# A change to a kernel

A Trainium2 kernel in raw Bass for eight cores. Each change is traced through the code before it is run; then its result is given, and at the end why.

## The inputs

From the reference program:

~~~python
kernel_name = 'mk_adj_seq_d4_adj_r2_3fea8d'
~~~

The reference program's inputs, by name, type and shape, before any split over the cores:

~~~text
x: float32 [8, 1024, 256]
adj: int32 [8, 1024, 1024]
L0_gnn_ln1_g: float32 [256]
L0_gnn_ln1_b: float32 [256]
L0_gnn_ln2_g: float32 [256]
L0_gnn_ln2_b: float32 [256]
L0_gnn_wq: float32 [256, 256]
L0_gnn_bq: float32 [256]
L0_gnn_wk: float32 [256, 256]
L0_gnn_bk: float32 [256]
L0_gnn_wv: float32 [256, 256]
L0_gnn_bv: float32 [256]
L0_gnn_wo: float32 [256, 256]
L0_gnn_bo: float32 [256]
L0_gnn_w1: float32 [256, 1024]
L0_gnn_b1: float32 [1024]
L0_gnn_w2: float32 [1024, 256]
L0_gnn_b2: float32 [256]
L1_gnn_W: float32 [512, 256]
L1_gnn_b: float32 [256]
L1_gnn_gamma: float32 [256]
L1_gnn_beta: float32 [256]
L2_gnn_Wq: float32 [256, 256]
L2_gnn_Wk: float32 [256, 256]
L2_gnn_Wv: float32 [256, 256]
L2_gnn_Wo: float32 [256, 256]
L2_gnn_bo: float32 [256]
L2_gnn_gamma: float32 [256]
L2_gnn_beta: float32 [256]
L3_gnn_Wq: float32 [2, 128, 256]
L3_gnn_bq: float32 [2, 128]
L3_gnn_Wk: float32 [2, 128, 256]
L3_gnn_bk: float32 [2, 128]
L3_gnn_Wc: float32 [2, 256, 256]
L3_gnn_ln_g: float32 [2, 256]
L3_gnn_ln_b: float32 [2, 256]
~~~

## The kernel

This version passes the check below. Parts that the changes do not touch are left out, as marked.

~~~python
import concourse.bass as bass
from concourse import mybir
from contextlib import ExitStack
F32 = mybir.dt.float32
F32R = mybir.dt.float32r
I32 = mybir.dt.int32
ALU = mybir.AluOpType
ACT = mybir.ActivationFunctionType
P = 128
D = 256
DC = D // P
BIG = 1.0e30
EPS = 1.0e-5
TURNED_BEFORE = 6
DV = D + 2
class Preload:
    def __init__(self, nc, ctx, N, w1, w2, w_fold, w_dir, gamma, beta, b1, b2):
        self.mask = ctx.enter_context(nc.sbuf_tensor("mask", [P, N // P, N], F32))
# ... lines 19 to 24 left out
        self.col = ctx.enter_context(nc.sbuf_tensor("mlp_col", [P, 2, DC], F32))
# ... lines 26 to 43 left out
class FirstNorm:
    def __init__(self, nc, ctx, x, z, tiles):
        def sb(name, shape):
            return ctx.enter_context(nc.sbuf_tensor(f"first_{name}", shape, F32))
        self.x, self.z, self.tiles = x, z, tiles
        self.stats, self.mean_var, self.c = sb("stats", [P, tiles, 6]), sb("mean_var", [P, tiles, 2]), sb("c", [P, 4, tiles])
        self.stats_part, self.stats_done, self.c_part, self.c_done, self.z_done = (
            nc.alloc_semaphore(name=f"first_{n}") for n in ("stats_part", "stats_done", "c_part", "c_done", "z_done"))
    def statistics(self, dve, t):
        dve.bn_stats(self.stats[:, t, :], self.x[:, t, :]).then_inc(self.stats_part, 1)
    def aggregate(self, dve):
        dve.wait_ge(self.stats_part, self.tiles)
        for t in range(self.tiles):
            dve.bn_aggr(self.mean_var[:, t, :], self.stats[:, t, :]).then_inc(self.stats_done, 1)
    def constants(self, pool, small):
        half, minus, eps = (small[:, k:k + 1].to_broadcast([P, self.tiles]) for k in range(3))
        pool.wait_ge(self.stats_done, self.tiles)
        pool.tensor_tensor(self.c[:, 0, :], self.mean_var[:, :, 1], eps, ALU.add).then_inc(self.c_part, 1)
        pool.wait_ge(self.c_part, 1)
        pool.tensor_tensor(self.c[:, 1, :], self.c[:, 0, :], half, ALU.pow).then_inc(self.c_part, 1)
        pool.wait_ge(self.c_part, 2)
        pool.tensor_tensor(self.c[:, 3, :], self.mean_var[:, :, 0], self.c[:, 1, :], ALU.mult).then_inc(self.c_part, 1)
        pool.wait_ge(self.c_part, 3)
        pool.tensor_tensor(self.c[:, 2, :], self.c[:, 3, :], minus, ALU.mult).then_inc(self.c_done, 1)
# ... lines 68 to 71 left out
class AttentionWeights:
    def __init__(self, nc, ctx, tag, wq, wk, wv, wo, bq, bk, bo, gamma, beta, score_scale, preload=None):
        def sb(name, shape, dt=F32):
            return ctx.enter_context(nc.sbuf_tensor(f"{tag}_{name}", shape, dt))
        self.folded = wo is not None
        self.sources, self.bq, self.bk, self.bo, self.gamma, self.beta = [wq, wk, wv] + [wo] * self.folded, bq, bk, bo, gamma, beta
        self.score_scale = score_scale
        self.preload = preload
        self.raw = preload.w_fold if preload else [sb(f"w_raw{i}", [P, DC, w.shape[1]]) for i, w in enumerate(self.sources)]
        QW = D if self.folded else P
        self.wq, self.wv = ([sb(f"{n}_{part}", [P, DC, w], F32R) for part in ("hi", "lo")] for n, w in (("wq", QW), ("wv", D)))
# ... lines 83 to 87 left out
            self.wk = [sb(f"wk_{part}", [P, DC, P], F32R) for part in ("hi", "lo")]
# ... lines 89 to 103 left out
    def fold(self, pe, j, m, banks):
# ... lines 105 to 109 left out
    def vector(self, dve, piece, banks=None):
        if piece == 0:
            dve.wait_ge(self.w_in, 16 * self.loads)
            if self.folded:
                for j in range(2):
                    dve.wait_ge(self.w_ps, j + 1)
                    dve.tensor_scalar(self.w_fold[j][:], banks[j][:].rearrange("p (c n) -> p c n", c=DC),
                                      self.score_scale if j == 0 else 1.0, None, ALU.mult).then_inc(self.w_part, 1)
            else:
                dve.tensor_scalar(self.raw[0][:], self.raw[0][:], self.score_scale, None, ALU.mult).then_inc(self.w_part, 1)
                dve.tensor_scalar(self.bqk[:, 0:1], self.bqk[:, 0:1], self.score_scale, None, ALU.mult).then_inc(self.w_part, 1)
        else:
            pairs = ([(self.w_fold[0], self.wq), (self.w_fold[1], self.wv)] if self.folded else
                     [(self.raw[0], self.wq), (self.raw[1], self.wk), (self.raw[2], self.wv)])
            full, (hi, lo) = pairs[piece - 1]
            dve.wait_ge(self.w_part, 2 * piece)
            dve.tensor_copy(hi[:], full[:]).then_inc(self.w_part, 1)
            dve.wait_ge(self.w_part, 2 * piece + 1)
            dve.tensor_tensor(lo[:], full[:], hi[:].bitcast(F32), ALU.subtract).then_inc(self.w_part, 1)
def attention_layers(nc, consts, direction, x_in, x_other, out, stored, mask, xT, qT, v, weights, N):
    T = N // P
    HALF = 512
    L = len(weights)
    RING = 3
    QC = [DC if w.folded else 1 for w in weights]
    order = []
    for w, qc in zip(weights, QC):
        q0, q1 = ([("Q", h, m) for m in range(qc)] for h in range(2))
        k0, k1 = ([("K", h, 0)] * (not w.folded) for h in range(2))
        order.append([("X", 0), ("X", 1), ("X", 2)] + q0 + k0 + [("V", 0), ("V", 1), ("X", 3), ("V", 2)] + k1 + q1 + [("V", 3)])
    order[0] = [("V", 1), ("X", 3), ("V", 2), ("Q", 1, 0), ("Q", 1, 1), ("V", 3)]
    base = [sum(len(o) for o in order[:l]) for l in range(L + 1)]
# ... lines 142 to 146 left out
    with nc.cleanup_on_exit(), ExitStack() as ctx:
        def sb(name, shape, dt=F32):
            return ctx.enter_context(nc.sbuf_tensor(f"att_{name}", shape, dt))
        def pb(name, shape):
            return ctx.enter_context(nc.psum_tensor(f"att_{name}", shape, F32))
        def sem(name):
            return nc.alloc_semaphore(name=f"att_{name}")
        ident, small = consts
        xT_hi, xT_lo = xT
# ... lines 156 to 167 stand in the diff
        ln_c = [sb(f"ln_c{j}", [P, 4]) for j in range(2)]
        ps_s = [pb("ps_s1", [P, N])]
        ps_p = pb("ps_p", [P, HALF])
        ps_o = pb("ps_o", [P, HALF])
        ps_s.insert(0, pb("ps_s0", [P, N]))
        ps_t = pb("ps_t", [P, N])
# ... lines 174 to 184 stand in the diff
        G = L * T
        @block.sync
        def _(sp):
            direction.sync(sp)
            sp.wait_ge(direction.new_done, T)
            for w in weights[1:]:
                w.sync(sp)
            out_t = out[0].rearrange("(t p) d -> t p d", p=P)
            for t in range(T):
                if t < T - 1:
                    sp.wait_ge(new_done, normed_by(G - T + t))
                else:
                    sp.wait_ge(last_done, L)
                sp.dma_start(out_t[t], xs[L % 2][:, t, :]).then_inc(stored, 16)
# ... lines 199 to 210 stand in the diff
                if g >= 2:
                    pool.wait_ge(normed, normed_by(g - 2))
                    if g % T == 1:
                        pool.wait_ge(last_done, g // T)
                pool.tensor_tensor(c[:, 0:1], mv[:, 1:2], small[:, 2:3], ALU.add).then_inc(rstd_part, 1)
                pool.wait_ge(rstd_part, 3 * g + 1)
                pool.tensor_tensor(c[:, 1:2], c[:, 0:1], small[:, 0:1], ALU.pow).then_inc(rstd_part, 1)
                pool.wait_ge(rstd_part, 3 * g + 2)
                pool.tensor_tensor(c[:, 3:4], mv[:, 0:1], c[:, 1:2], ALU.mult).then_inc(rstd_part, 1)
                pool.wait_ge(rstd_part, 3 * g + 3)
                pool.tensor_tensor(c[:, 2:3], c[:, 3:4], small[:, 1:2], ALU.mult).then_inc(rstd_done, 1)
            def affine(g):
                l, t = divmod(g, T)
                w, new = weights[l], xs[(l + 1) % 2][:, t, :]
                pool.wait_ge(normed, normed_by(g))
                pool.tensor_tensor(new, new, w.gamma_row[:], ALU.mult).then_inc(new_part, 1)
                pool.wait_ge(new_part, normed_by(g))
                pool.tensor_tensor(new, new, w.beta_row[:], ALU.add).then_inc(new_done, 1)
            direction.gpsimd(pool)
            for l, w in enumerate(weights):
                if w.folded:
# ... lines 232 to 241 stand in the diff
        @block.scalar
        def _(act):
            def high(l, i):
                kind, n, w = order[l][i], base[l] + i, weights[l]
                act.wait_ge(proj_full, n + 1)
                ps = bank(l, i)
                j, bias = kind[1], 0.0
                s = slice(j * HALF, (j + 1) * HALF)
                if kind[0] == "X":
                    dst, src = xT_hi[:, :, 2 * j * P:(2 * j + 2) * P], ps.rearrange("p (c n) -> p c n", c=DC)
                elif kind[0] == "Q":
                    dst, src, bias = qT_hi[:, kind[2], s], ps, 0.0 if w.folded else w.bqk[:, 0:1]
                elif kind[0] == "K":
                    dst, src, bias = kT[l][0][:, 0, s], ps, w.bqk[:, 1:2]
                else:
# ... lines 257 to 273 stand in the diff
                act.activation(xs[(l + 1) % 2][:, t, :], y[g % 2][:], ACT.Identity, bias=ln_c[g % 2][:, 2:3],
                               scale=ln_c[g % 2][:, 1:2]).then_inc(normed, 1)
            direction.scalar(act)
            for l in range(L):
# ... lines 278 to 287 stand in the diff
                        high(l + 1, g - end + EARLY)
        @block.tensor
        def _(pe):
            def three(out, l_hi, l_lo, r_hi, r_lo, n, last):
                pe.matmul(out, l_hi, r_hi, start=(n == 0), stop=False)
                pe.matmul(out, l_hi, r_lo, start=False, stop=False)
                return pe.matmul(out, l_lo, r_hi, start=False, stop=(n == last))
            def fill(l, i):
                kind, n, w, j = order[l][i], base[l] + i, weights[l], order[l][i][1]
                ps = bank(l, i)
                if n >= RING:
                    pe.wait_ge(proj_lo, n - RING + 1)
# ... lines 300 to 306 stand in the diff
                        pe.wait_ge(new_done, normed_by((l - 1) * T + 2 * j + 1))
                        if j == T // 2 - 1:
                            pe.wait_ge(last_done, l)
                    else:
                        pe.wait_ge(direction.new_done, T)
                    for c in range(DC):
                        for r in range(2):
                            mm = pe.transpose(ps[:, (2 * c + r) * P:(2 * c + r + 1) * P],
                                              xs[l % 2][:, 2 * j + r, c * P:(c + 1) * P], ident[:])
                elif kind[0] == "V":
                    if 2 * j >= TURNED_BEFORE or l > 0:
                        pe.wait_ge(proj_lo, place(l, ("X", j)))
                    for r in range(2):
                        ts = slice((2 * j + r) * P, (2 * j + r + 1) * P)
                        for c in range(DC):
                            mm = three(ps[:, r * D:(r + 1) * D], xT_hi[:, c, ts], xT_lo[:, c, ts], w.wv[0][:, c, :],
                                       w.wv[1][:, c, :], c, DC - 1)
                else:
                    if not w.folded:
                        pe.wait_ge(w.w_part, w.steps)
                    if 4 * j + 2 >= TURNED_BEFORE or l > 0:
                        pe.wait_ge(proj_lo, place(l, ("X", 2 * j + 1)))
                    matrix = w.wq if kind[0] == "Q" else w.wk
                    ws = slice(kind[2] * P, (kind[2] + 1) * P)
                    for c in range(DC):
                        mm = three(ps, matrix[0][:, c, ws], matrix[1][:, c, ws], xT_hi[:, c, s], xT_lo[:, c, s], c, DC - 1)
                mm.then_inc(proj_full, 1)
            def scores(g):
                l, t = divmod(g, T)
                if t == 0:
                    pe.wait_ge(proj_lo, max(place(l, kind) for kind in (("X",), ("K",), ("Q", 0))))
                if g >= 2:
                    pe.wait_ge(bias_used, g - 1)
                q = slice(t * P, (t + 1) * P)
                for h in range(2):
                    ks = slice(h * HALF, (h + 1) * HALF)
                    for c in range(QC[l]):
                        mm = three(ps_s[g % 2][:, ks], qT_hi[:, c, q], qT_lo[:, c, q], kT[l][0][:, c, ks], kT[l][1][:, c, ks],
                                   c, QC[l] - 1)
                mm.then_inc(score_full, 1)
# ... lines 347 to 371 stand in the diff
            for l in range(L):
                first, end = l * T, (l + 1) * T
                for i in range(EARLY if l else 0, len(order[l]) - 1):
                    fill(l, i)
                scores(first)
                fill(l, len(order[l]) - 1)
                scores(first + 1)
                turn(first)
                for g in range(first, end):
                    if g + 2 < end:
                        scores(g + 2)
                    if g + 1 < end:
                        turn(g + 1)
                    if g >= end - EARLY and l + 1 < L:
                        fill(l + 1, g - end + EARLY)
                    weigh(g)
# ... lines 388 to 396 stand in the diff
                dve.wait_ge(proj_hi, n + 1)
                ps = bank(l, i)
                j, bias = kind[1], None
                s = slice(j * HALF, (j + 1) * HALF)
                if kind[0] == "X":
                    s = slice(2 * j * P, (2 * j + 2) * P)
                    dst, src, hi = xT_lo[:, :, s], ps.rearrange("p (c n) -> p c n", c=DC), xT_hi[:, :, s]
                elif kind[0] == "Q":
                    dst, src, hi = qT_lo[:, kind[2], s], ps, qT_hi[:, kind[2], s]
                    bias = None if w.folded else w.bqk[:, 0:1]
                elif kind[0] == "K":
                    dst, src, hi, bias = kT[l][1][:, 0, s], ps, kT[l][0][:, 0, s], w.bqk[:, 1:2]
                else:
                    s = slice(2 * j, 2 * j + 2)
                    dst, src, hi = v_lo[:, s, 0:D], ps.rearrange("p (t n) -> p t n", n=D), v_hi[:, s, 0:D]
                if bias is None:
                    dve.tensor_tensor(dst, src, hi.bitcast(F32), ALU.subtract).then_inc(proj_lo, 1)
                else:
                    dve.scalar_tensor_tensor(dst, src, bias, hi.bitcast(F32), ALU.add, ALU.subtract).then_inc(proj_lo, 1)
# ... lines 416 to 451 stand in the diff
                dve.wait_ge(stats_part, g + 1)
                dve.bn_aggr(mean_var[g % 2][:], stats[:]).then_inc(stats_done, 1)
            def norm_last(l):
                g = (l + 1) * T - 1
                w, row, new = weights[l], y[g % 2], xs[(l + 1) % 2][:, T - 1, :]
                dve.wait_ge(stats_done, g + 1)
                dve.scalar_tensor_tensor(row[:], row[:], mean_var[g % 2][:, 0:1], w.gamma_row[:], ALU.subtract, ALU.mult)\
                   .then_inc(last_part, 1)
                if l + 1 < L:
                    low(l + 1, EARLY)
                dve.wait_ge(last_part, l + 1)
                dve.wait_ge(rstd_part, 3 * g + 2)
                dve.scalar_tensor_tensor(new, row[:], ln_c[g % 2][:, 1:2], w.beta_row[:], ALU.mult, ALU.add).then_inc(last_done, 1)
            for l in range(L):
                first, end = l * T, (l + 1) * T
                for i in range(EARLY + 1 if l else 0, len(order[l]) - 1):
                    low(l, i)
                shift(first)
                low(l, len(order[l]) - 1)
                shift(first + 1)
                p_low(first)
                for g in range(first, end):
                    if g + 2 < end:
# ... lines 475 to 485 stand in the diff
                    if g == end - 2 and l + 1 < L:
                        low(l + 1, 0)
                    if l == 0 and g < weights[1].pieces:
                        for w in weights[1:]:
                            w.vector(dve, g)
# ... lines 491 to 497 stand in the diff
class Direction:
    def __init__(self, sync, gpsimd, scalar, tensor, vector, out_full, out_read, proj_lo, new_done, tiles):
        self.sync, self.gpsimd, self.scalar, self.tensor, self.vector = sync, gpsimd, scalar, tensor, vector
        self.out_full, self.out_read, self.proj_lo, self.new_done, self.tiles = out_full, out_read, proj_lo, new_done, tiles
def direction_layer(nc, tag, consts, started, nextT, nextQ, nextV, following, x_tok, x_new, adj, mask, adjT, w_parts, bias, gamma, beta, N):
    T = N // P
    XB, YB = T // 2, T
    NP = XB + YB
    RING = 4
    HALF = 512
    NEXT = TURNED_BEFORE // 2
    with ExitStack() as ctx:
        def sb(name, shape, dt=F32):
            return ctx.enter_context(nc.sbuf_tensor(f"{tag}_{name}", shape, dt))
        def pb(name, shape):
            return ctx.enter_context(nc.psum_tensor(f"{tag}_{name}", shape, F32))
# ... lines 514 to 517 left out
        ident, small = consts
        kind_const = sb("kind_const", [P, 2])
        xT_hi, xT_lo = nextQ
        y_hi, y_lo = sb("y_hi", [P, T, 2, DV], F32R), sb("y_lo", [P, T, 2, DV], F32R)
        off = [sb(f"off{j}", [P, T, P]) for j in range(2)]
        adj_sb = [sb(f"adj_sb{j}", [P, T, P], I32) for j in range(2)]
        kind1 = [sb(f"kind1_{j}", [P, T, P], F32R) for j in range(2)]
        kind2 = [sb(f"kind2_{j}", [P, T, P], F32R) for j in range(2)]
        cnt, inv = sb("cnt", [P, 2, 1]), sb("inv", [P, 2, 1])
        mean1, mean12, y = sb("mean1", [P, D]), sb("mean12", [P, D]), sb("y", [P, D])
        stats, mean_var, ln_c = sb("stats", [P, 6]), sb("mean_var", [P, 2]), sb("ln_c", [P, 4])
        ps_o = [pb("ps_o1", [P, 2, HALF])]
        ring = [pb(f"ring{i}", [P, HALF]) for i in range(RING)]
        ps_o.insert(0, pb("ps_o0", [P, 2, HALF]))
        mlp = started.mlp
        names = ("rows_in kind_const_made ones_made proj_full proj_hi proj_lo kind1_made kind2_part kind2_made out_full out_read "
                 "fin_part stats_done rstd_part rstd_done normed new_part new_done mask_made")
        (rows_in, kind_const_made, ones_made, proj_full, proj_hi, proj_lo, kind1_made, kind2_part, kind2_made, out_full, out_read,
         fin_part, stats_done, rstd_part, rstd_done, normed, new_part, new_done, mask_made) = (sem(n) for n in names.split())
# ... lines 537 to 551 left out
        def sync(sp):
# ... lines 553 to 558 left out
            sp.wait_ge(mlp.out_full, T)
# ... lines 560 to 562 left out
            sp.dma_start(mask[:, EARLY_MASKS:T, :].bitcast(I32), adj_t[:, EARLY_MASKS:T, :]).then_inc(mask_in, 16)
# ... lines 564 to 567 left out
        def gpsimd(pool):
            started.gpsimd(pool)
            pool.wait_ge(rows_in, 16 * 3)
            for t in range(T):
                pool.wait_ge(stats_done, t + 1)
                pool.tensor_tensor(ln_c[:, 0:1], mean_var[:, 1:2], small[:, 2:3], ALU.add).then_inc(rstd_part, 1)
                pool.wait_ge(rstd_part, 3 * t + 1)
                pool.tensor_tensor(ln_c[:, 1:2], ln_c[:, 0:1], small[:, 0:1], ALU.pow).then_inc(rstd_part, 1)
                pool.wait_ge(rstd_part, 3 * t + 2)
                pool.tensor_tensor(ln_c[:, 3:4], mean_var[:, 0:1], ln_c[:, 1:2], ALU.mult).then_inc(rstd_part, 1)
                pool.wait_ge(rstd_part, 3 * t + 3)
                pool.tensor_tensor(ln_c[:, 2:3], ln_c[:, 3:4], small[:, 1:2], ALU.mult).then_inc(rstd_done, 1)
                if t < T - 1:
                    pool.wait_ge(normed, t + 1)
                    pool.tensor_tensor(x_new[:, t, :], x_new[:, t, :], gamma_row[:], ALU.mult).then_inc(new_part, 1)
                    pool.wait_ge(new_part, t + 1)
                    pool.tensor_tensor(x_new[:, t, :], x_new[:, t, :], beta_row[:], ALU.add).then_inc(new_done, 1)
        def scalar(act):
            def high(n):
                ps, hi, _ = parts_of(n)
                act.wait_ge(proj_full, n + 1)
                act.activation(hi, ps, ACT.Identity).then_inc(proj_hi, 1)
            def make_kind2(t):
# ... lines 591 to 596 left out
                if t >= 2:
                    act.wait_ge(out_full, t - 1)
                act.activation(kind2[j][:], off[j][:], ACT.Relu, bias=kind_const[:, 1:2], scale=-1.0).then_inc(kind2_made, 1)
            def normalise(t):
                act.wait_ge(rstd_done, t + 1)
                act.activation(x_new[:, t, :], y[:], ACT.Identity, bias=ln_c[:, 2:3], scale=ln_c[:, 1:2]).then_inc(normed, 1)
# ... lines 603 to 615 left out
        def tensor(pe):
            def three(out, l_hi, l_lo, r_hi, r_lo, n, last):
                pe.matmul(out, l_hi, r_hi, start=(n == 0), stop=False)
                pe.matmul(out, l_hi, r_lo, start=False, stop=False)
                return pe.matmul(out, l_lo, r_hi, start=False, stop=(n == last))
            def turn(n, src, i):
# ... lines 622 to 625 left out
                mm.then_inc(proj_full, 1)
            def turn_next(i):
                pe.wait_ge(proj_lo, NP + i - RING + 1)
                pe.wait_ge(new_done, 2 * i + 2)
                turn(NP + i, x_new, i)
            def project_next(n):
                kind, j = PROJECTED_BEFORE[n - NP - NEXT][0], PROJECTED_BEFORE[n - NP - NEXT][-1]
                pe.wait_ge(proj_lo, max(n - RING + 1, NP + 2))
# ... lines 634 to 644 left out
                mm.then_inc(proj_full, 1)
            def aggregate(t):
                j = t % 2
                pe.wait_ge(kind1_made, t + 1)
                if t >= 2:
                    pe.wait_ge(out_read, t - 1)
                for d, kind in ((0, kind1), (1, kind2)):
                    if d == 1:
                        pe.wait_ge(kind2_made, t + 1)
                    for k in range(T):
                        if t == 0 and d == 0:
                            if k == 0:
                                pe.wait_ge(ones_made, 3)
                            pe.wait_ge(proj_lo, XB + k + 1)
                        pe.matmul(ps_o[j][:, d, 0:DV], kind[j][:, k, :], y_hi[:, k, d, :], start=(k == 0), stop=False)
                        mm = pe.matmul(ps_o[j][:, d, 0:DV], kind[j][:, k, :], y_lo[:, k, d, :], start=False, stop=(k == T - 1))
                mm.then_inc(out_full, 1)
# ... lines 662 to 688 left out
        def vector(dve):
            def low(n):
                ps, hi, lo = parts_of(n)
# ... lines 692 to 759 left out
class HeadsBias:
    def __init__(self, nc, ctx, tag, adj, N):
        def sb(name, shape, dt=F32):
            return ctx.enter_context(nc.sbuf_tensor(f"{tag}_{name}", shape, dt))
        self.N = N
        self.adj_t = adj[0].rearrange("(t p) m -> t p m", p=P)
        self.edges = [sb(f"edges{j}", [P, N]) for j in range(2)]
        self.bias = [sb(f"bias{j}", [P, N]) for j in range(2)]
# ... lines 768 to 775 left out
    def make_edges(self, act, g, part):
# ... lines 777 to 779 left out
        half = slice(part * self.N // 2, (part + 1) * self.N // 2)
# ... lines 781 to 787 left out
    for j, part in enumerate(order):
# ... lines 789 to 794 left out
def heads_project(nc, tag, consts, x_in, x_tok, qT, kT, q_stack, k_stack, qk_in, v, bias, g1, b1, wq, bq, wk, bk, wv, bv, N):
    T = N // P
    HALF = 512
# ... lines 798 to 800 left out
    HT = T // 2
    XQ = 4
# ... lines 803 to 807 left out
    with ExitStack() as ctx:
        def sb(name, shape, dt=F32):
            return ctx.enter_context(nc.sbuf_tensor(f"{tag}_{name}", shape, dt))
# ... lines 811 to 814 left out
        w_hi, w_lo = ([sb(f"w_{part}{i}", [P, DC, D], F32R) for i in (1, 2)] for part in ("hi", "lo"))
# ... lines 816 to 822 left out
        ident, small = consts
# ... lines 824 to 841 left out
        def sync(sp):
            for j in range(XQ):
                part = slice(j * T // XQ, (j + 1) * T // XQ)
# ... lines 845 to 858 left out
        def gpsimd(pool):
# ... lines 860 to 865 left out
            for j in range(2):
                half = slice(j * HT, (j + 1) * HT)
# ... lines 868 to 885 left out
        def low_part(dve, tile):
# ... lines 887 to 889 left out
            hi, lo = (qT, kT)[kind == "K"]
# ... lines 891 to 894 left out
        def three(pe, out, l_hi, l_lo, r_hi, r_lo, n, last):
            pe.matmul(out, l_hi, r_hi, start=(n == 0), stop=False)
            pe.matmul(out, l_hi, r_lo, start=False, stop=False)
            return pe.matmul(out, l_lo, r_hi, start=False, stop=(n == last))
# ... lines 899 to 916 left out
        def scalar(act):
            for i, vector in enumerate((g1, b1, bq, bk)):
                act.dma_start(vec_rows[:, i, :], vector.rearrange("(c p) -> c p", p=P)).then_inc(vec_in, 16)
            def normalise(j):
                act.wait_ge(rstd_done, j + 1)
                for t in range(j * HT, j * HT + HT // 2):
                    act.activation(z[:, t, :], x_tok[:, t, :], ACT.Identity, bias=ln_c[:, 2, t:t + 1],
                                   scale=ln_c[:, 1, t:t + 1]).then_inc(z_done_a, 1)
# ... lines 925 to 1087 left out
class HeadsBuffers:
    def __init__(self, nc, ctx, tag, N):
        def sb(name, shape, dt=F32):
            return ctx.enter_context(nc.sbuf_tensor(f"{tag}_{name}", shape, dt))
        T, NG = N // P, H // GROUP
        self.wo = sb("wo_raw", [P, DC, D]), sb("wo_hi", [P, DC, D], F32R), sb("wo_lo", [P, DC, D], F32R)
        self.bo_row = sb("bo_row", [P, D])
        self.score = [sb(f"score{i}", [P, N]) for i in range(3)]
        self.row_min = [sb(f"row_min{i}", [P, 1]) for i in range(3)]
        self.prob = [sb(f"prob{i}", [P, N]) for i in range(2)]
# ... lines 1098 to 1100 left out
        self.inv, self.att = sb("inv", [P, H, 1]), sb("att", [P, H, HD])
# ... lines 1102 to 1105 left out
def heads_and_mlp(nc, tag, consts, x_res, x_new, qT, kT, q_stack, k_stack, qk_in, v, bias, buffers, preload, first_norm, wo, bo,
                  fold, w_dir_parts, adj, first, N):
    T = N // P
    HALF = 512
    NG = H // GROUP
    STEPS = T * H
    LAST = STEPS - 1
    with ExitStack() as ctx:
        def sem(name):
            return nc.alloc_semaphore(name=f"{tag}_{name}")
        ident = consts[0]
        (wo_raw, wo_hi, wo_lo), bo_row, score, row_min, prob = buffers.wo, buffers.bo_row, buffers.score, buffers.row_min, buffers.prob
        sums, probT, outT, inv, att, (attT_hi, attT_lo) = buffers.sums, buffers.probT, buffers.outT, buffers.inv, buffers.att, buffers.attT
        with ExitStack() as banks:
            def pb(name, shape):
                return banks.enter_context(nc.psum_tensor(f"{tag}_{name}", shape, F32))
            ps_t = [pb(f"ps_t{i}", [P, HALF]) for i in (1, 2)]
            ps_s = [pb(f"ps_s{j}", [P, N]) for j in range(2)]
            ps_t = [pb("ps_t0", [P, HALF])] + ps_t
            ps_o = pb("ps_o", [P, 2, NG, P])
# ... lines 1126 to 1170 left out
        def scalar(act):
            def exps(n):
                act.wait_ge(taken, n + 1)
                if n >= 2:
                    act.wait_ge(turned, 2 * (n - 1))
                g, h = divmod(n, H)
                act.activation(prob[n % 2][:], score[n % 3][:], ACT.Exp, bias=row_min[n % 3][:], scale=-1.0,
                               accum_out=sums[g % 3][:, h:h + 1]).then_inc(exp_done, 1)
# ... lines 1179 to 1213 left out
        def tensor(pe):
            def three(out, l_hi, l_lo, r_hi, r_lo, n, last):
                pe.matmul(out, l_hi, r_hi, start=(n == 0), stop=False)
                pe.matmul(out, l_hi, r_lo, start=False, stop=False)
                return pe.matmul(out, l_lo, r_hi, start=False, stop=(n == last))
# ... lines 1219 to 1379 left out
class FeedForward:
    def __init__(self, nc, ctx, tag, consts, x_tok, x_out, preload, following, w_dir_parts, first_norm, adj, N):
        def sb(name, shape, dt=F32):
            return ctx.enter_context(nc.sbuf_tensor(f"{tag}_{name}", shape, dt))
        def pb(name, shape):
            return ctx.enter_context(nc.psum_tensor(f"{tag}_{name}", shape, F32))
        def sem(name):
            return nc.alloc_semaphore(name=f"{tag}_{name}")
        self.HALF = HALF = 512
        self.CT = CT = HALF // P
        self.NC = N // HALF
        self.preload, self.following, self.w_dir_parts, self.first_norm = preload, following, w_dir_parts, first_norm
        self.ident, self.small = consts
# ... lines 1393 to 1403 left out
        self.ps_o = [pb(f"ps_o{i}", [P, HALF]) for i in range(2)]
# ... lines 1405 to 1413 left out
        self.z_done, self.res_done, self.out_full, self.x_done, self.mask_made, self.table_loaded = (
            sem(n) for n in "z_done res_done out_full x_done mask_made table_loaded".split())
# ... lines 1416 to 1421 left out
    def gpsimd(self, pool):
        CT, ln_c, mean_var = self.CT, self.ln_c, self.mean_var
        half, minus, eps = (self.small[:, k:k + 1].to_broadcast([P, CT]) for k in range(3))
# ... lines 1425 to 1446 left out
    def w2_high_part(self, act, k):
        part = self.w2_half[k]
        act.activation(self.w2[0][:, part, :], self.preload.w2[:, part, :], ACT.Identity).then_inc(self.w2_high, 1)
    def split_high(self, act, c):
        col = self.preload.col
        for d in range(DC):
            act.wait_ge(self.z_full, DC * c + d + 1)
            act.activation(self.zT_parts[0][:, d, :], self.ps_z[:, d, :], ACT.Identity, bias=col[:, 1, d:d + 1],
                           scale=col[:, 0, d:d + 1]).then_inc(self.zT_high, 1)
    def scalar(self, act):
# ... lines 1457 to 1459 left out
        for c in range(self.NC):
            for f in range(FT):
# ... lines 1462 to 1465 left out
                act.activation(h[f % 2][:], self.ps_h[f % 2][:], ACT.Gelu, bias=self.preload.b1_col[:, f:f + 1]).then_inc(self.h_gelu, 1)
# ... lines 1467 to 1471 left out
            if c + 1 < self.NC:
                act.wait_ge(self.rstd_done, c + 1)
                for t in range(CT):
                    act.activation(self.z[:, t, :], self.x_c[c + 1][:, t, :], ACT.Identity, bias=ln_c[:, 2, t:t + 1],
                                   scale=ln_c[:, 1, t:t + 1]).then_inc(self.z_done, 1)
# ... lines 1477 to 1487 left out
    def tensor(self, pe):
        CT, ps_h, ps_o = self.CT, self.ps_h, self.ps_o
        (w1_hi, w1_lo), (w2_hi, w2_lo), (zT_hi, zT_lo), (h_hi, h_lo) = self.w1, self.w2, self.zT_parts, self.h_parts
        def three(out, l_hi, l_lo, r_hi, r_lo, n, last):
            pe.matmul(out, l_hi, r_hi, start=(n == 0), stop=False)
            pe.matmul(out, l_hi, r_lo, start=False, stop=False)
            return pe.matmul(out, l_lo, r_hi, start=False, stop=(n == last))
# ... lines 1495 to 1506 left out
        def output(c, t, f):
# ... lines 1508 to 1514 left out
            if f == FT - 1:
                mm.then_inc(self.out_full, 1)
# ... lines 1517 to 1530 left out
    def w1_low_part(self, dve, k):
        part = self.w1_half[k]
# ... lines 1533 to 1535 left out
    def w2_low_part(self, dve, k):
        part = self.w2_half[k]
# ... lines 1538 to 1540 left out
    def split_low(self, dve, c, d):
# ... lines 1542 to 1546 left out
        dve.tensor_scalar(zT[:, d, :], self.ps_z[:, d, :], col[:, 0, d:d + 1], col[:, 1, d:d + 1], ALU.mult, ALU.add).then_inc(self.zT_made, 1)
        dve.wait_ge(self.zT_made, n + 1)
        dve.tensor_tensor(zT_lo[:, d, :], zT[:, d, :], zT_hi[:, d, :].bitcast(F32), ALU.subtract).then_inc(self.zT_low, 1)
    def vector(self, dve):
        CT, NC, h, (h_hi, h_lo) = self.CT, self.NC, self.h, self.h_parts
        stats, mean_var, w_dir_parts, preload = self.stats, self.mean_var, self.w_dir_parts, self.preload
        self.w1_low_part(dve, 1)
        for c in range(NC):
            last = c == NC - 1
            for f in range(FT):
# ... lines 1557 to 1563 left out
                dve.tensor_tensor(h_lo[:, f, :], h[f % 2][:], h_hi[:, f, :].bitcast(F32), ALU.subtract).then_inc(self.h_low, 1)
                if n in (1, 3):
                    self.w2_low_part(dve, n // 2)
            if not last:
# ... lines 1568 to 1570 left out
                for t in range(CT):
                    dve.bn_aggr(mean_var[:, t, :], stats[:, t, :]).then_inc(self.stats_done, 1)
            dve.wait_ge(self.res_done, c + 1)
            for t in range(CT):
# ... lines 1575 to 1577 left out
                dve.wait_ge(self.out_full, CT * c + t + 1)
                dve.tensor_tensor(self.x_new[c][:, t, :], self.ps_o[t % 2][:, 0:D], self.x_c[c][:, t, :], ALU.add).then_inc(self.x_done, 1)
# ... lines 1580 to 1585 left out
                if last and t == 0:
                    dve.tensor_copy(w_dir_parts[0][:], preload.w_dir).then_inc(self.w_part, 1)
                if last and t == 1:
                    dve.wait_ge(self.w_part, 1)
                    dve.tensor_tensor(w_dir_parts[1][:], preload.w_dir, w_dir_parts[0][:].bitcast(F32), ALU.subtract).then_inc(self.w_part, 1)
                if last and t == 1:
                    self.low_following(dve)
                if last and 2 * t < EARLY_MASKS:
                    dve.wait_ge(self.mask_in[t], 16)
                    for m in (2 * t, 2 * t + 1):
                        make_mask(dve, preload.mask, m).then_inc(self.mask_made, 1)
def graph_net(nc, x, adj, adj_turned, ln1_g, ln1_b, ln2_g, ln2_b, wq0, bq0, wk0, bk0, wv0, bv0, wo0, bo0, w1, b1, w2, b2,
              w_dir, b_dir, gamma1, beta1, wq2, wk2, wv2, wo2, bo2, gamma2, beta2, wq3, bq3, wk3, bk3, wc3, gamma3, beta3,
              out):
    B, N, _ = x.shape
    out_stored = nc.alloc_semaphore(name="out_stored")
    T = N // P
    L, _, F = wq3.shape
    with ExitStack() as tokens:
        x_a, x_b = (tokens.enter_context(nc.sbuf_tensor(f"x_{n}", [P, T, D], F32)) for n in "ab")
        consts = [tokens.enter_context(nc.sbuf_tensor(n, [P, w], F32)) for n, w in (("ident", P), ("small", 3))]
        preload = Preload(nc, tokens, N, w1, w2, (wq2, wk2, wv2, wo2), w_dir, ln2_g, ln2_b, b1, b2)
        with ExitStack() as heads:
            qT, kT = (preload.parts(i, N) for i in range(2))
            q_stack = heads.enter_context(nc.sbuf_tensor("q_stack", [PARTS * HD, H, N], F32R))
            k_stack = heads.enter_context(nc.sbuf_tensor("k_stack", [PARTS * HD, H, N], F32R))
            v = heads.enter_context(nc.sbuf_tensor("v_heads", [P, T, H, HD], F32))
            qk_in = [nc.alloc_semaphore(name=f"qk_in{c}") for c in range(DC + 1)]
            bias = HeadsBias(nc, heads, "bias", adj, N)
# ... lines 1615 to 1629 stand in the diff
            "L0_gnn_w1", "L0_gnn_b1", "L0_gnn_w2", "L0_gnn_b2", "L1_gnn_W", "L1_gnn_b", "L1_gnn_gamma", "L1_gnn_beta",
            "L2_gnn_Wq", "L2_gnn_Wk", "L2_gnn_Wv", "L2_gnn_Wo", "L2_gnn_bo", "L2_gnn_gamma", "L2_gnn_beta",
            "L3_gnn_Wq", "L3_gnn_bq", "L3_gnn_Wk", "L3_gnn_bk", "L3_gnn_Wc", "L3_gnn_ln_g", "L3_gnn_ln_b"]
def build_program(nc, shapes):
    args = []
    for name, (shape, dtype) in shapes.items():
        args.append(nc.dram_tensor(name, list(shape), dtype, kind="ExternalInput").ap())
    args.append(nc.dram_tensor("out", list(shapes["x"][0]), F32, kind="ExternalOutput").ap())
    graph_net(nc, *args)
def kernel(**inputs):
# ... lines 1640 to 1642 left out
    x, adj = np.asarray(inputs["x"]), np.asarray(inputs["adj"])
    B, N, _ = adj.shape
    adj_turned = adj.reshape(B, N // 128, 128, N // 128, 128).transpose(0, 1, 4, 3, 2)
# ... lines 1646 to 1651 left out
    cores = [{"x": np.ascontiguousarray(x[b:b + 1]), "adj": np.ascontiguousarray(adj[b:b + 1]),
              "adj_turned": np.ascontiguousarray(adj_turned[b:b + 1]), **shared} for b in range(B)]
# ... lines 1654 to 1657 left out
~~~

## The check

Each version is built for the chip and then run in the instruction-level simulator with its race detector on. The run must end, and the outputs must be finite and agree with the reference within bounds. A version can fail by a data race, a semaphore race, a deadlock, NaN or inf, wrong values, a read of memory that it has not written, or a refusal by the build. The simulator fills memory that was never written with NaN and refuses most reads of bytes that still belong to an earlier tile. The race detector takes semaphore waits and drains, with what follows from them, as order. Queue order serves between TensorE's matmuls and transposes, except in the row-tile case below; on another engine it does not order a compute instruction's write after an earlier compute instruction's read, whatever the distance. It also counts as data races, when nothing orders them, two engines on one PSUM bank and 32-partition quadrant, reads included; two matmuls from different row tiles of one tiling mode into one bank and quadrant; and two Pool instructions in which different Q7 cores both read or both write the same 16 partitions, the cores being counted from each operand's start partition. A wait on an engine's compute instruction covers its earlier compute instructions. Most reads of SBUF or PSUM bytes last written under another tensor's name are refused, padding included.

## Change 1, to the kernel above

~~~diff
--- before.py
+++ after.py
@@ -156,12 +156,12 @@
         qT_hi, qT_lo = qT
         k_own = [sb(f"kT_{part}", [P, 1, N], F32R) for part in ("hi", "lo")]
         kT = [(xT_hi, xT_lo) if w.folded else k_own for w in weights]
-        v_hi, v_lo = v
+        v_both, v_hi, v_lo = v
         score = [sb(f"score{j}", [P, N]) for j in range(2)]
-        prob = [sb(f"prob{j}", [P, T, P]) for j in range(2)]
+        prob = [sb(f"prob{j}", [P, N]) for j in range(2)]
         prob_hi, prob_lo = ([sb(f"prob_{part}{j}", [P, T, P], F32R) for j in range(2)] for part in ("hi", "lo"))
-        row_max = [sb(f"row_max{j}", [P, 1]) for j in range(2)]
-        has_key = [sb(f"has_key{j}", [P, 1]) for j in range(2)]
+        row_min = [sb(f"row_min{j}", [P, 1]) for j in range(2)]
+        row_sum, has_key = sb("row_sum", [P, L * T]), sb("has_key", [P, L * T])
         inv = sb("inv", [P, 2])
         y = [sb(f"y{j}", [P, D]) for j in range(2)]
         stats, mean_var = sb("stats", [P, 6]), [sb(f"mean_var{j}", [P, 2]) for j in range(2)]
@@ -174,11 +174,11 @@
         ring = [ps_p[:], ps_t[:, 0:HALF], ps_t[:, HALF:2 * HALF]]
         def bank(l, i):
             return ring[(base[l] + i + (l == 0)) % RING]
-        names = ("proj_full proj_hi proj_lo ones_made score_full bias_used shifted turned exp_done prob_high prob_low_1 "
-                 "prob_low_2 out_full out_read has_key_made inv_made stats_part stats_done rstd_part rstd_done normed new_part "
+        names = ("proj_full proj_hi proj_lo score_full bias_used turned exp_done prob_high prob_low "
+                 "out_full out_part out_read has_key_made inv_made stats_part stats_done rstd_part rstd_done normed new_part "
                  "new_done res_biased last_part last_done")
-        (proj_full, proj_hi, proj_lo, ones_made, score_full, bias_used, shifted, turned, exp_done, prob_high, prob_low_1,
-         prob_low_2, out_full, out_read, has_key_made, inv_made, stats_part, stats_done, rstd_part, rstd_done, normed, new_part,
+        (proj_full, proj_hi, proj_lo, score_full, bias_used, turned, exp_done, prob_high, prob_low,
+         out_full, out_part, out_read, has_key_made, inv_made, stats_part, stats_done, rstd_part, rstd_done, normed, new_part,
          new_done, res_biased, last_part, last_done) = (sem(n) for n in names.split())
         block = ctx.enter_context(nc.Block())
         xs = [x_in, x_other]
@@ -199,12 +199,6 @@
             sp.wait_ge(stored, 16 * T)
         @block.gpsimd
         def _(pool):
-            def p_low(g):
-                pool.wait_ge(prob_high, 2 * g + 2)
-                for k in (2, 3):
-                    part = slice(k * T // 4, (k + 1) * T // 4)
-                    pool.tensor_tensor(prob_lo[g % 2][:, part, :], prob[g % 2][:, part, :],
-                                       prob_hi[g % 2][:, part, :].bitcast(F32), ALU.subtract).then_inc(prob_low_2, 1)
             def norm_consts(g):
                 c, mv = ln_c[g % 2], mean_var[g % 2]
                 pool.wait_ge(stats_done, g + 1)
@@ -232,10 +226,7 @@
                     pool.wait_ge(proj_full, place(l, ("X",)))
                     pool.tensor_tensor(xs[l % 2][:], xs[l % 2][:], w.bo_row[:].unsqueeze(1).to_broadcast([P, T, D]), ALU.add)\
                         .then_inc(res_biased, 1)
-                p_low(l * T)
                 for g in range(l * T, (l + 1) * T):
-                    if g + 1 < (l + 1) * T:
-                        p_low(g + 1)
                     if g > l * T:
                         affine(g - 1)
                     norm_consts(g)
@@ -257,17 +248,19 @@
                     dst, src = v_hi[:, 2 * j:2 * j + 2, 0:D], ps.rearrange("p (t n) -> p t n", n=D)
                 act.activation(dst, src, ACT.Identity, bias=bias).then_inc(proj_hi, 1)
             def exps(g):
+                act.wait_ge(bias_used, g + 1)
+                if g >= 2:
+                    act.wait_ge(turned, 2 * (g - 1))
+                act.activation(prob[g % 2][:], score[g % 2][:], ACT.Exp, bias=row_min[g % 2][:], scale=-1.0,
+                               accum_out=row_sum[:, g:g + 1]).then_inc(exp_done, 1)
+            def p_high(g):
                 for h in range(2):
                     half = slice(h * T // 2, (h + 1) * T // 2)
                     act.wait_ge(turned, 2 * g + h + 1)
                     if g >= 2 and h == 0:
                         act.wait_ge(out_full, g - 1)
-                    act.activation(prob[g % 2][:, half, :], ps_t[:, h * HALF:(h + 1) * HALF].rearrange("p (t n) -> p t n", n=P),
-                                   ACT.Exp).then_inc(exp_done, 1)
-                for h in range(2):
-                    half = slice(h * T // 2, (h + 1) * T // 2)
-                    act.wait_ge(exp_done, 2 * g + h + 1)
-                    act.activation(prob_hi[g % 2][:, half, :], prob[g % 2][:, half, :], ACT.Copy).then_inc(prob_high, 1)
+                    act.activation(prob_hi[g % 2][:, half, :], ps_t[:, h * HALF:(h + 1) * HALF].rearrange("p (t n) -> p t n", n=P),
+                                   ACT.Copy).then_inc(prob_high, 1)
             def normalise(g):
                 l, t = divmod(g, T)
                 act.wait_ge(rstd_done, g + 1)
@@ -278,10 +271,14 @@
                 for i in range(EARLY if l else 0, len(order[l])):
                     high(l, i)
                 exps(l * T)
+                p_high(l * T)
+                exps(l * T + 1)
                 end = (l + 1) * T
                 for g in range(l * T, end):
                     if g + 1 < end:
-                        exps(g + 1)
+                        p_high(g + 1)
+                    if g + 2 < end:
+                        exps(g + 2)
                     if g > l * T:
                         normalise(g - 1)
                     if g >= end - EARLY and l + 1 < L:
@@ -300,7 +297,7 @@
                 elif n == RING - 1:
                     pe.wait_ge(direction.proj_lo, direction.tiles)
                 if l > 0 and 0 < i < RING:
-                    pe.wait_ge(exp_done, 2 * l * T)
+                    pe.wait_ge(prob_low, 2 * l * T)
                 s = slice(j * HALF, (j + 1) * HALF)
                 if kind[0] == "X":
                     if l > 0:
@@ -347,25 +344,24 @@
             def turn(g):
                 if g % T == 0:
                     pe.wait_ge(proj_lo, base[g // T + 1])
-                pe.wait_ge(shifted, g + 1)
+                pe.wait_ge(exp_done, g + 1)
                 for h in range(2):
                     if g > 0:
-                        pe.wait_ge(exp_done, 2 * (g - 1) + h + 1)
+                        pe.wait_ge(prob_low, 2 * (g - 1) + h + 1)
                     for k in range(h * T // 2, (h + 1) * T // 2):
-                        mm = pe.transpose(ps_t[:, k * P:(k + 1) * P], score[g % 2][:, k * P:(k + 1) * P], ident[:])
+                        mm = pe.transpose(ps_t[:, k * P:(k + 1) * P], prob[g % 2][:, k * P:(k + 1) * P], ident[:])
                     mm.then_inc(turned, 1)
             def weigh(g):
-                if g == 0:
-                    pe.wait_ge(ones_made, 3)
-                else:
+                if g > 0:
                     pe.wait_ge(out_read, g)
                 for k in range(T):
-                    if k == 0:
-                        pe.wait_ge(prob_low_1, g + 1)
-                    elif k == T // 2 or k == 3 * T // 4:
-                        pe.wait_ge(prob_low_2, 2 * g + 4 * k // T - 1)
-                    mm = three(ps_o[:, 0:DV], prob_hi[g % 2][:, k, :], prob_lo[g % 2][:, k, :], v_hi[:, k, :], v_lo[:, k, :],
-                               k, T - 1)
+                    if k % (T // 2) == 0:
+                        pe.wait_ge(prob_high, 2 * g + 2 * k // T + 1)
+                    pe.matmul(ps_o[:], prob_hi[g % 2][:, k, :], v_both[:, k, :], start=(k == 0), stop=False)
+                for k in range(T):
+                    if k % (T // 2) == 0:
+                        pe.wait_ge(prob_low, 2 * g + 2 * k // T + 1)
+                    mm = pe.matmul(ps_o[:, 0:D], prob_lo[g % 2][:, k, :], v_hi[:, k, :], start=False, stop=(k == T - 1))
                 mm.then_inc(out_full, 1)
             direction.tensor(pe)
             pe.wait_ge(direction.out_read, T - 1)
@@ -388,9 +384,6 @@
         @block.vector
         def _(dve):
             direction.vector(dve)
-            dve.memset(v_hi[:, :, D:D + 1].bitcast(F32), 1.0).then_inc(ones_made, 1)
-            dve.memset(v_hi[:, :, D + 1:DV].bitcast(F32), 0.0).then_inc(ones_made, 1)
-            dve.memset(v_lo[:, :, D:DV].bitcast(F32), 0.0).then_inc(ones_made, 1)
             inverses = 0
             def low(l, i):
                 kind, n, w = order[l][i], base[l] + i, weights[l]
@@ -416,36 +409,40 @@
             def shift(g):
                 dve.wait_ge(score_full, g + 1)
                 if g >= 2:
-                    dve.wait_ge(turned, 2 * (g - 1))
-                dve.tensor_tensor_reduce(score[g % 2][:], ps_s[g % 2][:], mask[:, g % T, :], 1.0, -3.0e38, ALU.add, ALU.max,
-                                         row_max[g % 2][:]).then_inc(bias_used, 1)
-                dve.wait_ge(bias_used, g + 1)
-                dve.tensor_scalar(score[g % 2][:], score[g % 2][:], row_max[g % 2][:], None, ALU.subtract).then_inc(shifted, 1)
-                dve.tensor_scalar(has_key[g % 2][:], row_max[g % 2][:], -0.1 * BIG, None, ALU.is_gt).then_inc(has_key_made, 1)
+                    dve.wait_ge(exp_done, g - 1)
+                dve.tensor_tensor_reduce(score[g % 2][:], ps_s[g % 2][:], mask[:, g % T, :], 1.0, 3.0e38, ALU.add, ALU.min,
+                                         row_min[g % 2][:]).then_inc(bias_used, 1)
+                if not weights[g // T].folded:
+                    dve.wait_ge(bias_used, g + 1)
+                    dve.tensor_scalar(has_key[:, g:g + 1], row_min[g % 2][:], 0.1 * BIG, None, ALU.is_lt).then_inc(has_key_made, 1)
             def p_low(g):
-                half = slice(0, T // 2)
-                dve.wait_ge(prob_high, 2 * g + 1)
-                dve.tensor_tensor(prob_lo[g % 2][:, half, :], prob[g % 2][:, half, :], prob_hi[g % 2][:, half, :].bitcast(F32),
-                                  ALU.subtract).then_inc(prob_low_1, 1)
+                for h in range(2):
+                    half = slice(h * T // 2, (h + 1) * T // 2)
+                    dve.wait_ge(prob_high, 2 * g + h + 1)
+                    dve.tensor_tensor(prob_lo[g % 2][:, half, :], ps_t[:, h * HALF:(h + 1) * HALF].rearrange("p (t n) -> p t n", n=P),
+                                      prob_hi[g % 2][:, half, :].bitcast(F32), ALU.subtract).then_inc(prob_low, 1)
             def finish(g):
                 nonlocal inverses
                 l, t = divmod(g, T)
-                dve.wait_ge(out_full, g + 1)
-                dve.reciprocal(inv[:, 0:1], ps_o[:, D:D + 1]).then_inc(inv_made, 1)
+                dve.wait_ge(exp_done, g + 1)
+                dve.reciprocal(inv[:, 0:1], row_sum[:, g:g + 1]).then_inc(inv_made, 1)
                 inverses += 1
                 dve.wait_ge(inv_made, inverses)
                 iv = inv[:, 0:1]
                 if weights[l].folded:
                     dve.wait_ge(res_biased, 1)
                 else:
-                    dve.wait_ge(has_key_made, g + 1)
+                    dve.wait_ge(has_key_made, g - T + 1)
                     iv = inv[:, 1:2]
-                    dve.tensor_tensor(iv, inv[:, 0:1], has_key[g % 2][:], ALU.mult).then_inc(inv_made, 1)
+                    dve.tensor_tensor(iv, inv[:, 0:1], has_key[:, g:g + 1], ALU.mult).then_inc(inv_made, 1)
                     inverses += 1
                     dve.wait_ge(inv_made, inverses)
                 if g >= 2:
                     dve.wait_ge(normed, normed_by(g - 2))
-                dve.scalar_tensor_tensor(y[g % 2][:], ps_o[:, 0:D], iv, xs[l % 2][:, t, :], ALU.mult, ALU.add).then_inc(out_read, 1)
+                dve.wait_ge(out_full, g + 1)
+                dve.scalar_tensor_tensor(y[g % 2][:], ps_o[:, D:2 * D], iv, xs[l % 2][:, t, :], ALU.mult, ALU.add).then_inc(out_part, 1)
+                dve.wait_ge(out_part, g + 1)
+                dve.scalar_tensor_tensor(y[g % 2][:], ps_o[:, 0:D], iv, y[g % 2][:], ALU.mult, ALU.add).then_inc(out_read, 1)
             def statistics(g):
                 dve.wait_ge(out_read, g + 1)
                 dve.bn_stats(stats[:], y[g % 2][:]).then_inc(stats_part, 1)
@@ -475,11 +472,9 @@
                         shift(g + 2)
                     if g == end - 1 and l + 1 < L:
                         low(l + 1, 1)
-                    if g == end - 2:
+                    if g + 1 < end:
                         p_low(g + 1)
                     finish(g)
-                    if g < end - 2:
-                        p_low(g + 1)
                     statistics(g)
                     if g == end - 1:
                         norm_last(l)
@@ -491,7 +486,7 @@
 TINY = 1.0e-13
 EARLY_MASKS = 6
 def make_mask(dve, mask, t):
-    return dve.tensor_scalar(mask[:, t, :], mask[:, t, :].bitcast(I32), 0.0, -BIG, ALU.is_equal, ALU.mult)
+    return dve.tensor_scalar(mask[:, t, :], mask[:, t, :].bitcast(I32), 0.0, BIG, ALU.is_equal, ALU.mult)
 KINDS_AT = (7, 9)
 MASKS_AT = (8, 10)
 PROJECTED_BEFORE = [("Q", 0, 0), ("Q", 0, 1), ("V", 0)]
@@ -1615,15 +1610,16 @@
             first_norm = FirstNorm(nc, heads, x_b, x_a, T // 2)
             first = heads_project(nc, "proj", consts, x, x_a, qT, kT, q_stack, k_stack, qk_in, v, bias, ln1_g, ln1_b, wq0, bq0, wk0, bk0, wv0, bv0, N)
             buffers = HeadsBuffers(nc, heads, "heads", N)
-        fold = AttentionWeights(nc, tokens, "fold_w", wq2, wk2, wv2, wo2, None, None, bo2, gamma2, beta2, float(D) ** -0.5, preload)
+        fold = AttentionWeights(nc, tokens, "fold_w", wq2, wk2, wv2, wo2, None, None, bo2, gamma2, beta2, -float(D) ** -0.5, preload)
         w_dir_parts = [tokens.enter_context(nc.sbuf_tensor(f"w_dir_{part}", [P, 2, DC, D], F32R)) for part in ("hi", "lo")]
         started = heads_and_mlp(nc, "heads", consts, x_a, x_b, qT, kT, q_stack, k_stack, qk_in, v, bias, buffers, preload, first_norm, wo0, bo0,
                       fold, w_dir_parts, adj, first, N)
         qT, xT = ([tokens.enter_context(nc.sbuf_tensor(f"{n}T_{part}", [P, DC, N], F32R)) for part in ("hi", "lo")] for n in "qx")
-        v = [tokens.enter_context(nc.sbuf_tensor(f"v_{part}", [P, T, DV], F32R)) for part in ("hi", "lo")]
-        direction = direction_layer(nc, "dir", consts, started, xT, qT, v, fold, x_a, x_b, adj, preload.mask, adj_turned, w_dir_parts, b_dir, gamma1, beta1, N)
+        v_both = tokens.enter_context(nc.sbuf_tensor("v_both", [P, T, 2 * D], F32R))
+        v = [v_both, v_both[:, :, 0:D], v_both[:, :, D:2 * D]]
+        direction = direction_layer(nc, "dir", consts, started, xT, qT, v[1:], fold, x_a, x_b, adj, preload.mask, adj_turned, w_dir_parts, b_dir, gamma1, beta1, N)
         last = [AttentionWeights(nc, tokens, f"att{k}_w", wq3[k], wk3[k], wc3[k], None, bq3[k], bk3[k], None, gamma3[k],
-                                 beta3[k], float(F) ** -0.5) for k in range(L)]
+                                 beta3[k], -float(F) ** -0.5) for k in range(L)]
         attention_layers(nc, consts, direction, x_b, x_a, out, out_stored, preload.mask, xT, qT, v, [fold] + last, N)
 _WEIGHTS = ["L0_gnn_ln1_g", "L0_gnn_ln1_b", "L0_gnn_ln2_g", "L0_gnn_ln2_b",
             "L0_gnn_wq", "L0_gnn_bq", "L0_gnn_wk", "L0_gnn_bk", "L0_gnn_wv", "L0_gnn_bv", "L0_gnn_wo", "L0_gnn_bo",
~~~

### Trace

1. Hunks in order.
 - `v` unpacks to three. `prob` becomes `[P, N]`. `row_max` gives way to `row_min`, and `row_sum` and `has_key` become `[P, L * T]`.
 - Semaphores `ones_made`, `shifted`, `prob_low_1` and `prob_low_2` go; `prob_low` and `out_part` come.
 - Pool loses `p_low`.
 - ACT: `exps` works from `score` to `prob` with `accum_out`; `p_high` reads `ps_t`.
 - PE: the `fill` wait changes, `turn` transposes `prob`, and `weigh` uses `v_both` 512 wide.
 - DVE: the memsets go; `shift`, `p_low`, `finish` and the loop order change.
 - `make_mask` gives `BIG`, and both score scales turn negative.
 - `v_both` is one tensor with two views.

2. Is the sign algebra consistent? `wq` (folded) or `raw[0]` and `bqk[:, 0:1]` carry `-F**-0.5`; K is unscaled. Hence `score = -s + BIG*masked`, the row minimum is `-max(s)`, and `Exp` with `scale=-1.0, bias=row_min` gives exp(s - max). A masked entry gives exp(-1e30) = 0. A fully masked row has a minimum near 1e30, so `is_lt` against `0.1 * BIG` yields 0, as `is_gt` did before. The sum is at least 1, so the reciprocal is finite. No printed reader of `preload.mask` depends on the old sign other than `shift`.

3. Are the output terms right? `ps_o[:]` receives prob_hi·[v_hi | v_lo], and columns 0:256 also receive prob_lo·v_hi. `finish` computes `ps_o[:, D:2 * D]`·iv + x, then `ps_o[:, 0:D]`·iv + y. All three products appear once. Only the first matmul (k = 0) has `start`, and it covers all 512 columns, so the later narrower ones accumulate. The upper half gets no `stop` of its own; the Trainium skill's PSUM page says that on hardware `last_mm` has no observable effect and a synchronised partial read is allowed.

4. Operand legality. The 512 fp32 columns fill exactly one bank of `ps_o`. `p_low` takes `ps_t` from PSUM and `prob_hi` from SBUF; both `finish` operations take one PSUM tensor. The 24 names match the 24 unpacked semaphores. `v[1:]` passes two views with the same `[:, s, 0:D]` slicing; the lines of `direction_layer` that slice them are left out. V storage falls from 2·8·258·4 = 16512 bytes to 16384, and the new columns are small.

5. Who writes `v_both` before `weigh(0)`? `high` writes `v_hi` and `low` writes `v_lo`, both views of that name. `turn(first)` waits `proj_lo >= base[l + 1]`, so all of the layer's lows, and the highs behind them, precede. The tiles projected early are covered by `pe.wait_ge(direction.proj_lo, direction.tiles)` in `fill`. Nothing reads columns 256 and 257 of the old layout, so the removed memsets leave no orphan wait.

6. `ps_t` by bank, half h being one bank. `turn(g)` writes half h after `prob_low >= 2(g-1)+h+1`; ACT reads after `turned >= 2g+h+1`; DVE reads after `prob_high >= 2g+h+1` and raises `prob_low`. For g = 1, h = 0 PE waits 1, which is `p_low(0)` half 0, itself behind ACT's read of that half. ACT on half 1 and DVE on half 0 are different banks. At the layer change, `fill(l,1)` lands on `ring[1]`, because base[1] = 6 and base[2] = 18 are multiples of 3. It waits `prob_low >= 2 * l * T`: with T = 8, l = 1 this is 16, reached by `p_low(7)`. That closes both readers.

7. SBUF slots.
 - `prob[g%2]`: `exps(g)` waits `turned >= 2(g-1)`, the end of `turn(g-2)`.
 - `score` and `row_min`: `shift(g)` waits `exp_done >= g-1`, the end of `exps(g-2)`.
 - `prob_hi`: `p_high(g)` waits `out_full >= g-1`, the end of `weigh(g-2)`; `prob_lo` follows through `prob_high`.

8. Does `shift(g+2)` overwrite `row_min` while DVE's own `has_key(g)` may still read it? Queue order does not serve here, and `shift(g+2)` stands before `finish(g)`. However, `shift(g+1)` lies between, and in unfolded layers it executes `dve.wait_ge(bias_used, g + 2)` on its own reduce, which was issued after `has_key(g)`. A wait on a compute instruction covers its engine's earlier compute instructions, so the read is finished. At a layer's end the `inv_made` waits do the same.

9. The count of `has_key_made`: only unfolded layers increment, so g = 8 makes it 1 and the wait is g - 8 + 1 = 1; g = 15 waits 8. Only weight 0 is folded, so the offset of T holds for every later layer.

10. `finish` hazards. `reciprocal` now follows `exp_done` rather than `out_full`. Its write of `inv[:, 0:1]` meets the previous `finish` reads, which `statistics` closes by `dve.wait_ge(out_read, g + 1)`. `y` is written, waited through `out_part`, then read and rewritten at the same addresses. Its older reader on ACT is covered by `normed_by(g - 2)`. `norm_last`'s last read of `row` is followed by `inv_made` waits before that slot returns. `weigh(g+1)` waits `out_read`, behind both reads of `ps_o`.

11. Deadlock, first trips, g = 0. `shift(0)` needs `scores(0)`; the last low and `shift(1)` follow. `exps(0)` raises `exp_done` to 1, and `turn(0)` runs. `p_high(0)` and `p_low(0)` follow; `exps(1)` needs `shift(1)`, placed before `p_low(0)`. In the loop at 0, `scores(2)` needs `bias_used` 1, and `turn(1)` needs `exp_done` 2 and `prob_low` 2. `p_high(1)` and `p_low(1)` come next, then `weigh(0)` and `finish(0)`. No backward edge appears.

12. A middle trip, g = 4. `p_low(5)` needs `p_high(5)`, which needs `out_full` 4, that is `weigh(3)`; PE issues this before `turn(5)`, and its `out_read` 3 is long met. `exps(6)` needs `shift(6)`, which needs `exp_done` 5. No cycle.

13. The last trips. At g = 6 `p_low(7)` precedes `finish(6)`. At g = 7 PE's `fill(1,1)` needs `prob_low` 16, already reached, then `weigh(7)`. DVE's `low(1,1)` precedes `finish(7)` and needs ACT's `high`, after `normalise(6)`, which depends on `finish(6)` from the previous trip. The chain is open-ended downwards.

14. Removed Pool `p_low`: its waits on `prob_high` guarded only its own reads. `norm_consts` and `affine` keep `stats_done`, `normed` and `last_done`. First writes over `direction`'s freed space by `exps(0)` come behind `bias_used`, then `score_full`, whose PE predecessors include `direction.new_done`.

15. Weighing: no fault is found. The riskiest new access is `row_min` rewritten after DVE's own `has_key` read, closed by `dve.wait_ge(bias_used, g + 1)` in the next `shift`. The remaining doubt is the left-out slicing of `nextV`. The forecast is that the version passes.

Verdict before the run: it passes the check (chance of passing: 88 in 100).

### Result

The version failed with a data race.

~~~text
RaceCondition: Single-core race (core 0)
WRITE(att_mean_var1) without proper synchronization with prior op READ(att_mean_var1) which is Pool instruction #131, but this WRITE is only synchronized with Pool instructions through #130.
Prior Instruction I-449 :  PL TensorTensor wait:S[att_rstd_part]>=23 out=[dt.float32@att_ln_c1_set+3:[[4, 128], [1, 1]]] in=[dt.float32@att_mean_var1_set:[[2, 128], [1, 1]], dt.float32@att_ln_c1_set+1:[[4, 128], [1, 1]]] op=AluOpType.mult  update:S[att_rstd_part]++1
Current Instruction I-6547 : DVE BNStatsAggregate wait:S[att_stats_part]>=10 out=[dt.float32@att_mean_var1_set:[[2, 128], [1, 2]]] in=[dt.float32@att_stats_set:[[6, 128], [1, 6]]]  update:S[att_stats_done]++1
~~~

## Trying a fix

The refused write is `bn_aggr` in `statistics(9)`: its own wait is `att_stats_part` >= 10, and 9 % 2 picks `att_mean_var1`. The prior op waits `att_rstd_part` >= 23 = 3·7 + 2, so it is the third operation of `norm_consts(7)`, Pool #131, reading `mv[:, 0:1]`. DVE's knowledge ends at #130, the `pow`, which is what `norm_last(0)` awaits with `3 * g + 2`. Tile 7 is normalised on DVE, not ACT, so the `normed` wait in `finish(9)` likely reaches only `normalise(6)`. Before the change, Pool's `p_low(8)` stood behind `norm_consts(7)`, and `weigh(8)` awaited its `prob_low_2`, so `out_full` carried the order to DVE. Removing Pool's `p_low` cut that path. A repair can make DVE await the third operation of a layer's last tile; `norm_last` already waits on that semaphore, one count short.

~~~diff
--- before.py
+++ after.py
@@ -458,5 +458,5 @@
                     low(l + 1, EARLY)
                 dve.wait_ge(last_part, l + 1)
-                dve.wait_ge(rstd_part, 3 * g + 2)
+                dve.wait_ge(rstd_part, 3 * g + 3)
                 dve.scalar_tensor_tensor(new, row[:], ln_c[g % 2][:, 1:2], w.beta_row[:], ALU.mult, ALU.add).then_inc(last_done, 1)
             for l in range(L):
~~~

The third operation of `norm_consts(7)` raises `rstd_part` to 24, so a wait for `3 * g + 3` in `norm_last` covers both reads of `mean_var` before `statistics(9)`, and likewise at each later layer end. Pool reaches that count after `stats_done` 8 and its own waits, with nothing needed from later DVE work, so no cycle forms. Other tiles are covered through `rstd_done` and `normed`. The remaining risk is another order that Pool's `p_low` carried across a layer change; none is found. Chance of passing: 88 in 100.

The patched version passed the check.

The run confirms that the reported pair is ordered and no second fault shows; the patched version was not run on a chip. It cures the fault. It gives up the overlap of the last `scalar_tensor_tensor` in `norm_last` with Pool's third operation, in the final layer too, where no later `bn_aggr` needs it. A wait for `g + 1` on `rstd_done` would serve too, since the fourth operation stands behind the third on Pool. The reach of `normed_by(7)` was a guess at left-out lines.

## Why change 1 failed

The deciding rule is the check's: a wait on an engine's compute instruction covers its earlier compute instructions, and not its later ones. Before the change DVE received that cover at third hand, through `dve.wait_ge(out_full, g + 1)` in `finish(8)`.

On a chip the engines are unsynchronised, as the Trainium skill's overview says, so the overlap is possible. By the printed code the multiply feeds only columns 3 and 2 of `ln_c`. For tile 7 nothing reads them, since `norm_last` takes column 1. Output would likely be unharmed (not run).

The trace in hindsight. Step 14 is wrong. "Removed Pool `p_low`: its waits on `prob_high` guarded only its own reads" looks at the waits and forgets the increments of `prob_low_2`, which PE awaited in `weigh` and DVE relied on through `out_full`.

Step 7 lists reused slots but leaves out `mean_var`, although the removed chain touched its reader's engine. Step 10 checks `y` through `normed_by(g - 2)` and does not ask whether the same wait serves `mean_var` when g - 2 is a layer's last tile.

The printed code shows it: ACT's `normalise(g - 1)` stops at tile 6 of the layer, `norm_last` stopped at `3 * g + 2`, and Pool still reads `mv[:, 0:1]` in the operation after that. Step 15 therefore ranked `row_min`, a closed risk, highest, and its "no fault is found" and its forecast are wrong. The counts in steps 4, 6, 9 and 12 hold.

To carry over. When a block is removed from an engine's queue, follow its increments to every later waiter, and recheck each reused buffer that the engine reads or writes, above all at a layer's last tile where a different path replaces the usual one.
